# Start-up low-rank factor products spread over four 32-row groups and four PSUM banks, with a second warm-up stage on the tensor engine

A Trainium2 kernel in raw Bass, reviewed for correctness before it was run.

## The reference

~~~python
import numpy as np
import jax
import jax.numpy as jnp
def _softmax(x, axis=-1):
    return jax.nn.softmax(x, axis=axis)
def _gelu(x):
    return jax.nn.gelu(x, approximate=True)
def _silu(x):
    return jax.nn.silu(x)
def _sigmoid(x):
    return jax.nn.sigmoid(x)
def _layernorm(x, axis=-1, eps=1e-05):
    m = jnp.mean(x, axis=axis, keepdims=True)
    v = jnp.var(x, axis=axis, keepdims=True)
    return (x - m) / jnp.sqrt(v + eps)
def _scatter_add(tgt, idx, src, axis=0):
    return tgt.at[idx].add(src)
def _segment_sum(src, seg, n):
    return jax.ops.segment_sum(src, seg, n)
kernel_name = 'mk_adaln_ffn_d1_seqx_r4_67fd82'
def setup_inputs(seed: int=0):
    np.random.seed(seed)
    _w = jnp.asarray
    def _rec_inputs():
        import jax
        import jax.numpy as jnp
        _rk = jax.random.key(seed)
        x = -0.0003929 + 0.9999 * jax.random.normal(jax.random.fold_in(_rk, 1), (2, 1024, 256), jnp.float32)
        _lenS = 1024 - jax.random.randint(jax.random.fold_in(_rk, 7), (2,), 0, max(1, 1024 // 4) + 1, jnp.int32)
        _lenS2 = 1024 - jax.random.randint(jax.random.fold_in(_rk, 8), (2,), 0, max(1, 1024 // 4) + 1, jnp.int32)
        itok_B_0_7 = jax.random.randint(jax.random.fold_in(_rk, 11), (2,), 0, 8, jnp.int32)
        return (x, itok_B_0_7)
    x, itok_B_0_7 = _rec_inputs()
    def _L0_cond_setup():
        import jax, jax.numpy as jnp
        import numpy as np
        B, S, D, F = (32, 128, 256, 1024)
        R_COMMON, R_DOMAIN, E = (16, 16, 8)
        ALPHA = 2.0
        def _expert_lora(x, expert_ids, Wa, Wb):
            Ab = Wa[expert_ids]
            Bb = Wb[expert_ids]
            low = jnp.einsum('bsd,brd->bsr', x, Ab)
            return ALPHA * jnp.einsum('bsr,bor->bso', low, Bb)
        key = jax.random.key(seed)
        ks = jax.random.split(key, 12)
        sd = lambda k, shape: jax.random.normal(k, shape, dtype=jnp.float32) * (1.0 / np.sqrt(shape[-1]))
        return {'hidden_states': jax.random.normal(ks[0], (B, S, D), dtype=jnp.float32), 'expert_ids': jax.random.randint(ks[1], (B,), 0, E, dtype=jnp.int32), 'wi': sd(ks[2], (F, D)), 'wo': sd(ks[3], (D, F)), 'common_wi_a': sd(ks[4], (R_COMMON, D)), 'common_wi_b': sd(ks[5], (F, R_COMMON)), 'common_wo_a': sd(ks[6], (R_COMMON, F)), 'common_wo_b': sd(ks[7], (D, R_COMMON)), 'experts_wi_a': sd(ks[8], (E, R_DOMAIN, D)), 'experts_wi_b': sd(ks[9], (F, R_DOMAIN)) * jnp.ones((E, 1, 1)) * 0.0 + sd(ks[9], (E, F, R_DOMAIN)), 'experts_wo_a': sd(ks[10], (E, R_DOMAIN, F)), 'experts_wo_b': sd(ks[11], (E, D, R_DOMAIN))}
    _L0_cond_all = _L0_cond_setup()
    _L0_cond_in = {k: v for k, v in _L0_cond_all.items() if k in ('wi', 'wo', 'common_wi_a', 'common_wi_b', 'common_wo_a', 'common_wo_b', 'experts_wi_a', 'experts_wi_b', 'experts_wo_a', 'experts_wo_b')}
    del _L0_cond_all
    def _L0_ffn_setup():
        import jax, jax.numpy as jnp
        import numpy as np
        B, T, H = (8, 512, 256)
        F = 1024
        E = 8
        TOP_K = 2
        key = jax.random.key(seed)
        ks = jax.random.split(key, 6)
        s_h = 1.0 / np.sqrt(H)
        s_f = 1.0 / np.sqrt(F)
        return {'hidden_states': jax.random.normal(ks[0], (B, T, H), dtype=jnp.float32), 'gate_w': jax.random.uniform(ks[1], (H, E), minval=-s_h, maxval=s_h, dtype=jnp.float32), 'w1': jax.random.uniform(ks[2], (E, H, F), minval=-s_h, maxval=s_h, dtype=jnp.float32), 'b1': jax.random.uniform(ks[3], (E, F), minval=-s_h, maxval=s_h, dtype=jnp.float32), 'w2': jax.random.uniform(ks[4], (E, F, H), minval=-s_f, maxval=s_f, dtype=jnp.float32), 'b2': jax.random.uniform(ks[5], (E, H), minval=-s_f, maxval=s_f, dtype=jnp.float32)}
    _L0_ffn_all = _L0_ffn_setup()
    _L0_ffn_in = {k: v for k, v in _L0_ffn_all.items() if k in ('gate_w', 'w1', 'b1', 'w2', 'b2')}
    del _L0_ffn_all
    return {'x': x, 'itok_B_0_7': itok_B_0_7, 'L0_cond_wi': _L0_cond_in['wi'], 'L0_cond_wo': _L0_cond_in['wo'], 'L0_cond_common_wi_a': _L0_cond_in['common_wi_a'], 'L0_cond_common_wi_b': _L0_cond_in['common_wi_b'], 'L0_cond_common_wo_a': _L0_cond_in['common_wo_a'], 'L0_cond_common_wo_b': _L0_cond_in['common_wo_b'], 'L0_cond_experts_wi_a': _L0_cond_in['experts_wi_a'], 'L0_cond_experts_wi_b': _L0_cond_in['experts_wi_b'], 'L0_cond_experts_wo_a': _L0_cond_in['experts_wo_a'], 'L0_cond_experts_wo_b': _L0_cond_in['experts_wo_b'], 'L0_ffn_gate_w': _L0_ffn_in['gate_w'], 'L0_ffn_w1': _L0_ffn_in['w1'], 'L0_ffn_b1': _L0_ffn_in['b1'], 'L0_ffn_w2': _L0_ffn_in['w2'], 'L0_ffn_b2': _L0_ffn_in['b2']}
def reference(x, itok_B_0_7, L0_cond_wi, L0_cond_wo, L0_cond_common_wi_a, L0_cond_common_wi_b, L0_cond_common_wo_a, L0_cond_common_wo_b, L0_cond_experts_wi_a, L0_cond_experts_wi_b, L0_cond_experts_wo_a, L0_cond_experts_wo_b, L0_ffn_gate_w, L0_ffn_w1, L0_ffn_b1, L0_ffn_w2, L0_ffn_b2):
    import jax
    import jax.numpy as jnp
    def _L0_cond_ref(hidden_states, expert_ids, wi, wo, common_wi_a, common_wi_b, common_wo_a, common_wo_b, experts_wi_a, experts_wi_b, experts_wo_a, experts_wo_b):
        import jax, jax.numpy as jnp
        import numpy as np
        B, S, D, F = (32, 128, 256, 1024)
        R_COMMON, R_DOMAIN, E = (16, 16, 8)
        ALPHA = 2.0
        def _expert_lora(x, expert_ids, Wa, Wb):
            Ab = Wa[expert_ids]
            Bb = Wb[expert_ids]
            low = jnp.einsum('bsd,brd->bsr', x, Ab)
            return ALPHA * jnp.einsum('bsr,bor->bso', low, Bb)
        x = hidden_states
        hidden_i = jnp.einsum('bsd,fd->bsf', x, wi)
        hidden_i += ALPHA * jnp.einsum('bsr,fr->bsf', jnp.einsum('bsd,rd->bsr', x, common_wi_a), common_wi_b)
        hidden_i += _expert_lora(x, expert_ids, experts_wi_a, experts_wi_b)
        hidden_i = jax.nn.relu(hidden_i)
        hidden_o = jnp.einsum('bsf,df->bsd', hidden_i, wo)
        hidden_o += ALPHA * jnp.einsum('bsr,dr->bsd', jnp.einsum('bsf,rf->bsr', hidden_i, common_wo_a), common_wo_b)
        hidden_o += _expert_lora(hidden_i, expert_ids, experts_wo_a, experts_wo_b)
        return hidden_o
    def _L0_ffn_ref(hidden_states, gate_w, w1, b1, w2, b2):
        import jax, jax.numpy as jnp
        import numpy as np
        B, T, H = (8, 512, 256)
        F = 1024
        E = 8
        TOP_K = 2
        b, t, h = hidden_states.shape
        seq_rep = hidden_states.mean(axis=1)
        router_logits = seq_rep @ gate_w
        probs = jax.nn.softmax(router_logits.astype(jnp.float32), axis=-1)
        top_w, top_i = jax.lax.top_k(probs, TOP_K)
        top_w = top_w / top_w.sum(axis=-1, keepdims=True)
        top_w = top_w.astype(hidden_states.dtype)
        combine = jnp.zeros((b, E), dtype=hidden_states.dtype)
        combine = combine.at[jnp.arange(b)[:, None], top_i].set(top_w)
        out = jnp.zeros_like(hidden_states)
        for e in range(E):
            hmid = jax.nn.gelu(jnp.einsum('bth,hf->btf', hidden_states, w1[e]) + b1[e], approximate=False)
            y = jnp.einsum('btf,fh->bth', hmid, w2[e]) + b2[e]
            out = out + combine[:, e][:, None, None] * y
        return out
    x = x + _L0_ffn_ref(_L0_cond_ref(x, itok_B_0_7, L0_cond_wi, L0_cond_wo, L0_cond_common_wi_a, L0_cond_common_wi_b, L0_cond_common_wo_a, L0_cond_common_wo_b, L0_cond_experts_wi_a, L0_cond_experts_wi_b, L0_cond_experts_wo_a, L0_cond_experts_wo_b), L0_ffn_gate_w, L0_ffn_w1, L0_ffn_b1, L0_ffn_w2, L0_ffn_b2)
    return x
_drawn_inputs = setup_inputs
def setup_inputs(seed=0):
    import zlib
    import numpy as np
    out = dict(_drawn_inputs(seed))
    spreads = {}
    factors = {'L0_ffn_b1': 7.306, 'L0_ffn_b2': 6.188}
    for name, (base, spread) in spreads.items():
        noise = np.random.default_rng([zlib.crc32(name.encode()), seed]).standard_normal(out[name].shape)
        drawn = base * np.exp(spread * noise) if base else spread * noise
        out[name] = jnp.asarray(drawn.astype(out[name].dtype))
    for name, factor in factors.items():
        out[name] = (out[name] * factor).astype(out[name].dtype)
    return out
~~~

## The kernel before

This version passed the check below.

Parts that the change does not touch are left out, as marked.

~~~python
from contextlib import ExitStack
import concourse.bass as bass
from concourse import mybir
F32 = mybir.dt.float32
F32R = mybir.dt.float32r
BF16 = mybir.dt.bfloat16
I32 = mybir.dt.int32
ALU = mybir.AluOpType
ACT = mybir.ActivationFunctionType
AX_X = mybir.AxisListType.X
P = 128
TOK = 512
ALPHA = 2.0
TOP_K = 2
def build(nc, ids, xT, wiT, woT, early, lora, gate, w1, w2, b12, outT):
    D, NTOK = outT.shape
    F = wiT.shape[0] * 2 * P
    E = w1.shape[0]
    NB = ids.shape[1]
    KD = D // P
    FB = F // P
    SEQ = NTOK // NB
    NT = SEQ // TOK
    G = lora.shape[1] // 4
    LR = 3 * G
    assert 4 * G == P and KD == 2 and NT == 2 and NB == 2 and FB == 8 and D == 2 * P
    SETS = FB // 2
    SW = 2 * P
    STAGES = [(0, None), (1, None), (0, 0), (0, 1), (1, 0), (1, 1)]
    NSET = SETS * len(STAGES)
    N_COND = SETS * NB
# ... lines 32 to 37 left out
    GROUP_FIRST = [0, SETS, N_COND, N_COND + TOP_K * SETS]
    GROUP_LAST = [g - 1 for g in GROUP_FIRST[1:]] + [NSET - 1]
    PLAIN = [n for n in range(N_COND) if n not in (SETS, SETS + 1)]
    PLAIN_TILES = [(0, 0), (1, 0), (0, 1), (1, 1)]
    SEVEN_TILES = [(0, 0), (1, 1), (1, 0), (0, 1)]
    SEVEN = ["m1", "m6", "m2", "m7", "m5", "m4", "m3"]
# ... lines 44 to 50 left out
        return sum(7 if seven(n) else 4 for n in range(q))
    def up_count(q, what):
        return ups_before(q) + (SEVEN.index(what) if seven(q) else what) + 1
    S1, S3, S2, S4 = 4, 5, 6, 7
    T1, T3, T2, T4 = 4, 5, 6, 7
    OPERANDS = {"m1": (0, 0), "m2": (2, 2), "m3": (S4, 3), "m4": (3, T4), "m5": (S1, T1), "m6": (S2, T2),
                "m7": (S3, T3)}
    UP_FACTOR_AT = {0: [1], 1: [2], 2: [3, 4], 3: [5], 5: [6], 6: [7]}
    PRODUCTS = []
    for n in range(N_COND):
        ups = [("u", to) for to in UP_FACTOR_AT.get(n, ())]
        PRODUCTS += ups[:1] + [("d", n)] + ups[1:]
    def product_count(side, q):
        return PRODUCTS.index((side, q)) + 1
    def products_to(q):
        return max(product_count("d", q), *(product_count("u", to) for to in UP_FACTOR_AT.get(q, [1])))
    TOTAL_AT = {5: 0, 9: 1}
    LOGITS_AT = {5: 0, 10: 1}
    EXP_AT = {5: 0, 11: 1}
    FIRST_AT = {5: 0, 11: 1}
    SECOND_AT = {6: 0, 11: 1}
    LOGITS_BANK = {5: 1, 10: 0}
    MIX_B2_AT = {13: 0, 20: 1}
    READY_SEQ = [1, 0, 1]
    RAW_HI_AT = {1: [(0, 0), (0, 1)], 9: [(2, 0)], 10: [(2, 1)]}
    RAW_LO_AT = {2: [(0, 0), (0, 1), (0, 2), (0, 3)], 6: [(1, 0), (1, 1), (1, 2), (1, 3)],
                 11: [(2, 0), (2, 1)], 12: [(2, 2), (2, 3)]}
    SUM_AT = {1: [(0, 0), (0, 1)], 2: [(0, 2), (0, 3)], 9: [(2, 0), (2, 1)], 10: [(2, 2), (2, 3)]}
    SUM_HI_AT = {2: [(0, 0), (0, 1)], 12: [(2, 0)], 13: [(2, 1)]}
    SUM_LO_AT = {3: [(0, 0), (0, 1), (0, 2), (0, 3)], 7: [(1, 0), (1, 1), (1, 2), (1, 3)], 13: [(2, 0), (2, 1)], 14: [(2, 2), (2, 3)]}
    LORA_HI_AT = {1: [(0, 4), (1, 0)], 2: [(1, 2), (1, 1)], 3: [(1, 3)], 4: [(1, 4)]}
    NU, ND = 3, 3
    NLOT = SETS + 1
    LOT = 2 * SW
    WARM_UP = 12
    with ExitStack() as ctx:
        def sb(name, shape, dt=F32):
            return ctx.enter_context(nc.sbuf_tensor(name, shape, dt))
        def sem(name):
            return ctx.enter_context(nc.semaphore(name))
        hid_ps = ctx.enter_context(nc.psum_tensor("hid_ps", [P, 4, TOK], F32))
        out_ps = ctx.enter_context(nc.psum_tensor("out_ps", [P, KD * NT, TOK], F32))
        x_sb = sb("x_sb", [P, NB, NT, KD, TOK])
        y_sb = sb("y_sb", [P, KD, SEQ])
        zeros = y_sb[:, 0, 0:TOK // 2].bitcast(BF16)
        t_sum = sb("t_sum", [P, 4, TOK])
        act_hi = sb("act_hi", [P, NB, 8, TOK], F32R)
        act_lo = sb("act_lo", [P, NB, 8, TOK], F32R)
        up_raw = sb("up_raw", [P, NU, 8 * P])
        up_hi = sb("up_hi", [P, NU, 8 * P], F32R)
        up_lo = sb("up_lo", [P, NU, 8 * P], F32R)
        down_raw = sb("down_raw", [P, ND, 2 * D])
        down_hi = sb("down_hi", [P, ND, 2 * D], F32R)
        down_lo = sb("down_lo", [P, ND, 2 * D], F32R)
        lora_first = sb("lora_first", [G, LOT + SW])
        lora_raw = sb("lora_raw", [P, NLOT * LOT])
        lora_st = sb("lora_st", [LR, (NLOT + 2) * LOT], F32R)
        r1_sb = sb("r1_sb", [P, TOK])
        r2_sb = sb("r2_sb", [P, TOK])
        r3_sb = sb("r3_sb", [P, TOK])
        hid_hi = sb("hid_hi", [P, 4, TOK], F32R)
        hid_lo = sb("hid_lo", [P, 4, TOK], F32R)
        gate_sb = sb("gate_sb", [P, KD, E])
        bias_sb = sb("bias_sb", [P, NB, TOP_K, FB + KD])
        tok_sum = sb("tok_sum", [P, NB, NT, KD])
        tok_all = sb("tok_all", [P, NB, KD])
        ones = sb("ones", [P, P], F32R)
        term = sb("term", [P, KD, E])
        term_hi = sb("term_hi", [P, KD, E], F32R)
        term_lo = sb("term_lo", [P, KD, E], F32R)
        rank = sb("rank", [P, E])
        logit = sb("logit", [P, E])
        neg_max = sb("neg_max", [P, 1])
        expo = sb("expo", [P, E])
        exp_sum = sb("exp_sum", [P, 1])
        prob = sb("prob", [P, E])
        key = sb("key", [P, E])
        onehot = sb("onehot", [P, E])
        small = sb("small", [P, 8])
        mix = sb("mix", [P, NB, TOP_K])
        mixed_b2 = sb("mixed_b2", [P, NB, 2, KD])
        chosen = sb("chosen", [P, NB, TOP_K], I32)
        s_zero, s_rank, s_gate, s_out = sem("s_zero"), sem("s_rank"), sem("s_gate"), sem("s_out")
        s_x0 = [sem(f"s_x0{kd}") for kd in range(KD)]
        s_x0b, s_x1 = sem("s_x0b"), sem("s_x1")
        s_lora_first = sem("s_lora_first")
        s_up_raw = [sem(f"s_up_raw{n}") for n in range(NU)]
        s_down_raw = [sem(f"s_down_raw{n}") for n in range(ND)]
        s_lora = [[sem(f"s_lora{b}{i}") for i in range(NLOT)] for b in range(NB)]
# ... lines 140 to 146 left out
        s_x0hi, s_up0hi = sem("s_x0hi"), sem("s_up0hi")
        s_r2, s_r3, s_add, s_hid_lo, s_merge, s_raw_lo, s_sum_lo, s_fin, s_final = (
            sem(n) for n in ("s_r2", "s_r3", "s_add", "s_hid_lo", "s_merge", "s_raw_lo", "s_sum_lo", "s_fin", "s_final"))
        s_up0lo, s_merge0, s_tok = sem("s_up0lo"), sem("s_merge0"), sem("s_tok")
        s_read = sem("s_read")
# ... lines 152 to 157 left out
        def half(b, t):
            return slice(b * SEQ + t * TOK, b * SEQ + (t + 1) * TOK)
        def block(n, width=P):
            return slice(n * width, (n + 1) * width)
        def up_width(q):
            return 8 * P if seven(q) else 4 * P
        def const_at(b):
            return b * 2 * LOT
        def set_at(b, i):
            return const_at(b) + SW if i == 0 else 2 * NB * LOT + (i - 1) * LOT
        def down_factor_at(b, i):
            return const_at(b) + LOT + SW if i == 0 else set_at(b, i) + SW
        def lot_at(b, lot):
            return const_at(b) + lot * LOT if lot < 2 else 2 * NB * LOT + (lot - 2) * LOT
        def lora_lo(eng, b, lot, n):
            is_a = (n == 0) == (lot == 0)
            rows = slice(G, 2 * G) if is_a else slice(2 * G, 3 * G)
            to = slice(lot_at(b, lot) + n * SW, lot_at(b, lot) + (n + 1) * SW)
            raw = slice(lot * LOT + n * SW, lot * LOT + (n + 1) * SW)
            eng.tensor_tensor(lora_st[rows, to], lora_raw[rows, raw], f32(lora_st[rows, to]), ALU.subtract)\
               .then_inc(s_llo[b][lot], 1)
        LORA_HI = [(0, 1), (0, 0), (0, 3), (0, 2)] + [lot for q in sorted(LORA_HI_AT) for lot in LORA_HI_AT[q]]
        def lots_of(side, q):
            i = q % SETS
            own = i + 1 if i else (0 if side == "u" else 1)
            return sorted({0 if side == "u" else 1, own})
        def load_up(eng, q):
            n, i = q % NU, q % SETS
# ... lines 186 to 209 left out
        ENDS = [(0, 0), (1, 0), (0, 1), (1, 1)]
        FINAL = [(0, 0, slice(0, TOK)), (1, 0, slice(0, TOK)), (0, 1, slice(0, TOK)),
# ... lines 212 to 220 left out
        def _(eng):
            def number(ap):
                return eng.value_load(ap, min_val=0, max_val=E - 1)
            def load_lora(b, lot, e):
                if b:
                    eng.wait_ge(s_llo[0][lot], 2)
                cols = block(lot, LOT)
                eng.dma_start(lora_raw[:, cols], lora[bass.ds(e, 1), :, cols].rearrange("e r c -> (e r) c"))\
                   .then_inc(s_lora[b][lot], 16)
# ... lines 230 to 237 left out
            e = number(ids[0:1, 0:1])
            eng.dma_start(lora_first[:, :], early[bass.ds(e, 1), :, :].rearrange("e r c -> (e r) c"))\
               .then_inc(s_lora_first, 16)
            load_x0(eng, 1)
            eng.dma_start(x_sb[:, 0, 1, :, :], xT[0, :, 1, :, :]).then_inc(s_x0b, 16)
# ... lines 243 to 291 left out
        def _(eng):
            for e in range(E):
                ins = eng.memset(rank[:, e:e + 1], float(E - e))
            ins.then_inc(s_rank, 1)
            sums = [0]
            def weight_sums(q):
                w, n = up_raw[:, q % NU, :], q % NU
                if cond(q):
                    eng.wait_ge(s_merge, product_count("u", q))
                else:
                    eng.wait_ge(s_up_raw[n], 16 * (q // NU + 1))
                eng.tensor_tensor(w[:, block(S3)], w[:, block(0)], w[:, block(1)], ALU.subtract)
                eng.tensor_tensor(w[:, block(S1)], w[:, block(1)], w[:, block(3)], ALU.add).then_inc(s_sums, 1)
                sums[0] += 1
                eng.wait_ge(s_sums, sums[0])
                eng.tensor_tensor(w[:, block(S2)], w[:, block(S1)], w[:, block(0)], ALU.subtract).then_inc(s_sums, 1)
                sums[0] += 1
                eng.wait_ge(s_sums, sums[0])
                eng.tensor_tensor(w[:, block(S4)], w[:, block(2)], w[:, block(S2)], ALU.subtract).then_inc(s_sums, 1)
                sums[0] += 1
            def up_low(q):
                n = q % NU
                eng.wait_ge(s_up_hi, q)
                for at in range(0, up_width(q), 4 * P):
                    cols = slice(at, at + 4 * P)
                    ins = eng.tensor_tensor(up_lo[:, n, cols], up_raw[:, n, cols], f32(up_hi[:, n, cols]), ALU.subtract)
                ins.then_inc(s_up_lo, 1)
            def down_low(q):
                n = q % ND
# ... lines 321 to 433 left out
        def _(eng):
# ... lines 435 to 440 left out
            def lora_high(b, lot):
                eng.wait_ge(s_lora[b][lot], 16)
                if b and lot >= 2:
                    eng.wait_ge(s_prod, product_count("d", lot - 1))
                eng.activation(lora_st[:, block(0, LOT).start + lot_at(b, lot):lot_at(b, lot) + LOT],
                               lora_raw[0:LR, block(lot, LOT)], ACT.Copy).then_inc(s_lhi, 1)
            def up0_high(kd):
                eng.wait_ge(s_merge0, kd + 1)
                cols = block(kd, SW)
                eng.activation(up_hi[:, 0, cols], up_raw[:, 0, cols], ACT.Copy).then_inc(s_up0hi, 1)
            def up_high(q):
# ... lines 452 to 454 left out
                else:
                    eng.wait_ge(s_merge, product_count("u", q))
                if q >= NU:
                    eng.wait_ge(s_up, ups_before(q - NU + 1))
                eng.activation(up_hi[:, n, 0:up_width(q)], up_raw[:, n, 0:up_width(q)], ACT.Copy).then_inc(s_up_hi, 1)
            def down_high(q):
                n = q % ND
                if cond(q):
                    eng.wait_ge(s_merge, product_count("d", q))
                else:
                    eng.wait_ge(s_down_raw[n], 16 * (q // ND + 1))
# ... lines 466 to 501 left out
            def cond_out(b, t):
# ... lines 503 to 507 left out
                for kd in range(KD):
                    eng.activation(y_sb[:, kd, t * TOK:(t + 1) * TOK], out_ps[:, kd * NT + t, :], ACT.Copy,
                                   accum_out=tok_sum[:, b, t, kd:kd + 1]).then_inc(s_y, 1)
            def raw_high(p, kd):
# ... lines 512 to 623 left out
        def _(eng):
# ... lines 625 to 631 left out
            def up_product(q, w, a, bank, start, stop, low_ready=None, onto=False):
                b, n = seq_of(q), q % NU
                return three(hid_ps[:, bank, :], (up_hi[:, n, block(w)], up_lo[:, n, block(w)]),
                             (act_hi[:, b, a, :], act_lo[:, b, a, :]), start, stop, low_ready, onto)
            def bank_free(q, bank):
# ... lines 637 to 640 left out
                if bank == 0 and 0 < q <= N_COND and seven(q - 1):
                    eng.wait_ge(s_merge, products_to(q - 1))
                if bank == 3 and 1 <= q < N_COND and not seven(q):
                    eng.wait_ge(s_merge, products_to(q))
            def operands(q):
                eng.wait_ge(s_up_hi, q)
# ... lines 647 to 651 left out
            def first_pair(t):
                for kd in range(KD):
                    eng.wait_ge(s_x0hi, t * KD + kd + 1)
                    eng.wait_ge(s_up0hi, kd + 1)
                    for f in range(2):
                        w = up_hi[:, 0, block(kd * 2 + f)]
                        eng.matmul(hid_ps[:, 2 * t + f, :], w, act_hi[:, 0, kd * NT + t, :], start=(kd == 0), stop=False)
                    eng.wait_ge(s_x0lo[kd][t], 1)
                    for f in range(2):
                        w = up_hi[:, 0, block(kd * 2 + f)]
                        eng.matmul(hid_ps[:, 2 * t + f, :], w, act_lo[:, 0, kd * NT + t, :], start=False, stop=False)
                for f in range(2):
                    for kd in range(KD):
                        eng.wait_ge(s_up0lo, kd + 1)
                        ins = eng.matmul(hid_ps[:, 2 * t + f, :], up_lo[:, 0, block(kd * 2 + f)],
                                         act_hi[:, 0, kd * NT + t, :], start=False, stop=(kd == KD - 1))
                    ins.then_inc(s_up, 1)
            def plain_tile(q, j):
                f, t = PLAIN_TILES[j]
                bank_free(q, j)
                for kd in range(KD):
                    ins = up_product(q, kd * 2 + f, kd * NT + t, j, kd == 0, kd == KD - 1,
                                     first_low(q) if j + kd == 0 else None)
                ins.then_inc(s_up, 1)
            def one_of_seven(q, what, bank, start):
                if start:
                    bank_free(q, bank)
                up_product(q, *OPERANDS[what], bank, start, True, first_low(q) if what == "m1" else None,
                           onto=not start).then_inc(s_up, 1)
            def down_pair(q, j, kd, low_ready=None):
# ... lines 682 to 684 left out
                mine = [m for m in range(4) if tiles(q)[m][1] == t]
                return three(out_ps[:, bank, :], (down_hi[:, n, cols], down_lo[:, n, cols]),
                             (hid_hi[:, j, :], hid_lo[:, j, :]), q in GROUP_FIRST and j == mine[0],
                             q in GROUP_LAST and j == mine[1], low_ready)
            def out_free(q, j):
                g, t = GROUP_FIRST.index(q), tiles(q)[j][1]
                if g == 0:
                    eng.wait_ge(s_merge0, KD)
                    eng.wait_ge(s_merge, product_count("d", 0))
                elif g <= NB:
                    eng.wait_ge(s_y, NT * KD * (g - 1) + KD * (t + 1))
                else:
                    eng.wait_ge(s_fin, KD * (t + 1))
            def down(q, j):
                if q < 0:
                    return
                eng.wait_ge(s_hid_lo, 4 * q + j + 1)
                if j == 0:
                    eng.wait_ge(s_down_hi, q + 1)
                if q in GROUP_FIRST:
                    out_free(q, j)
                for kd in range(KD):
                    ins = down_pair(q, j, kd, (s_down_lo, q + 1) if j + kd == 0 else None)
                ins.then_inc(s_down, 1)
            def last_downs():
                q = NSET - 1
                eng.wait_ge(s_down_lo, q + 1)
                for j in (0, 2):
                    eng.wait_ge(s_hid_lo, 4 * q + j + 1)
                    for kd in range(KD):
                        ins = down_pair(q, j, kd)
                        if j == 2:
                            ins.then_inc(s_done, 1)
                for kd in range(KD):
                    for j in (1, 3):
                        if kd == 0:
                            eng.wait_ge(s_hid_lo, 4 * q + j + 1)
                        ins = down_pair(q, j, kd)
                    ins.then_inc(s_done, 1)
            def raw_up_factor(q, *outs):
                eng.wait_ge(s_lora_first, 16)
                own = block(1 + q, SW)
                for kd in range(KD):
                    ins = eng.matmul(outs[kd], lora_first[:, block(kd)], lora_first[:, own], start=True, stop=True)
                    if q == 0:
                        ins.then_inc(s_prod0, 1)
                if q:
                    ins.then_inc(s_prod, 1)
            def up_factor(q, *outs):
                b, i = seq_of(q), q % SETS
                for lot in lots_of("u", q):
                    eng.wait_ge(s_llo[b][lot], 2)
                for kd in range(KD):
                    at = const_at(b) + kd * P
                    ins = eng.matmul(outs[kd], lora_st[:, at:at + P],
                                     lora_st[:, set_at(b, i):set_at(b, i) + SW], start=True, stop=True)
                ins.then_inc(s_prod, 1)
            def down_factor(q, out):
                b, i = seq_of(q), q % SETS
                for lot in lots_of("d", q):
                    eng.wait_ge(s_llo[b][lot], 2)
                for f in range(2):
                    at = down_factor_at(b, i) + f * P
                    ins = eng.matmul(out[:, block(f, D)], lora_st[:, at:at + P],
                                     lora_st[:, const_at(b) + LOT:const_at(b) + LOT + D], start=True, stop=True)
                ins.then_inc(s_prod, 1)
            def factors_to(q):
                bank = 0 if seven(q) else 3
                return hid_ps[:, bank, :], (s_hid_lo, 4 * q + 1 if seven(q) else 4 * q)
            def next_up_factor(q):
                bank, free = factors_to(q)
                for to in UP_FACTOR_AT.get(q, ())[:1]:
                    eng.wait_ge(*free)
                    up_factor(to, bank[:, 0:SW], bank[:, SW:2 * SW])
            def next_down_factor(q):
                if q < N_COND:
                    bank, free = factors_to(q)
                    if q in UP_FACTOR_AT:
                        eng.wait_ge(s_merge, product_count("u", UP_FACTOR_AT[q][0]))
                    else:
                        eng.wait_ge(*free)
                    down_factor(q, bank)
            def later_up_factor(q):
                bank, _ = factors_to(q)
                for to in UP_FACTOR_AT.get(q, ())[1:]:
                    eng.wait_ge(s_merge, product_count("d", q))
                    up_factor(to, bank[:, 0:SW], bank[:, SW:2 * SW])
            def router_logits(q):
                if q not in LOGITS_AT:
                    return
                b, bank = LOGITS_AT[q], LOGITS_BANK[q]
                if bank == 0:
                    eng.wait_ge(s_hid_lo, 4 * q + 1)
                else:
                    eng.wait_ge(s_ones, 1)
                    eng.wait_ge(s_r2, sevens_before(q) + 1)
                eng.wait_ge(s_term_hi, b + 1)
                eng.matmul(hid_ps[:, bank, 0:KD * E], ones[:, :], term_hi[:, :, :].rearrange("p k e -> p (k e)"),
                           start=True, stop=True)
                eng.wait_ge(s_term_lo, b + 1)
                eng.matmul(hid_ps[:, bank, KD * E:2 * KD * E], ones[:, :], term_lo[:, :, :].rearrange("p k e -> p (k e)"),
                           start=True, stop=True).then_inc(s_logit, 1)
            def warm_up(count):
                for _ in range(count):
                    eng.matmul(hid_ps[:, 0, :], zeros[:, 0:P], zeros, start=True, stop=True)
            eng.wait_ge(s_zero, 1)
            warm_up(WARM_UP)
            raw_up_factor(0, out_ps[:, 0, 0:SW], out_ps[:, 1, 0:SW])
            raw_up_factor(1, out_ps[:, 2, 0:SW], out_ps[:, 2, SW:2 * SW])
            first_pair(0)
            first_pair(1)
            down_factor(0, out_ps[:, 3, :])
            for q in range(1, NSET):
                operands(q)
                if seven(q):
                    one_of_seven(q, "m1", 0, True)
                    one_of_seven(q, "m6", 1, True)
                    down(q - 1, 0)
                    eng.wait_ge(s_r1, sevens_before(q) + 1)
                    one_of_seven(q, "m2", 0, False)
                    one_of_seven(q, "m7", 2, True)
                    down(q - 1, 1)
                    if cond(q):
                        router_logits(q)
                    one_of_seven(q, "m5", 3, True)
                    if cond(q):
                        next_up_factor(q)
                    eng.wait_ge(s_r3, sevens_before(q) + 1)
                    one_of_seven(q, "m4", 2, False)
                    if not cond(q):
                        router_logits(q)
                    down(q - 1, 2)
                    if cond(q):
                        next_down_factor(q)
                    eng.wait_ge(s_add, 3 * sevens_before(q) + 1)
                    one_of_seven(q, "m3", 3, False)
                    down(q - 1, 3)
                else:
                    plain_tile(q, 0)
                    if q > 1:
                        down(q - 1, 0)
                        next_up_factor(q)
                        plain_tile(q, 1)
                    else:
                        plain_tile(q, 1)
                        down(q - 1, 0)
                        next_up_factor(q)
                    down(q - 1, 1)
                    next_down_factor(q)
                    plain_tile(q, 2)
                    later_up_factor(q)
                    down(q - 1, 2)
                    plain_tile(q, 3)
                    down(q - 1, 3)
            last_downs()
        @program.vector
        def _(eng):
            def lora_low(b, lot):
                eng.wait_ge(s_lhi, LORA_HI.index((b, lot)) + 1)
                for n in range(2):
                    lora_lo(eng, b, lot, n)
            def merge0(kd):
                if kd == 0:
                    eng.wait_ge(s_up_raw[0], 16)
                eng.wait_ge(s_prod0, kd + 1)
                cols = block(kd, SW)
                eng.scalar_tensor_tensor(out=up_raw[:, 0, cols], in0=out_ps[:, kd, 0:SW], scalar=ALPHA,
                                         in1=up_raw[:, 0, cols], op0=ALU.mult, op1=ALU.add).then_inc(s_merge0, 1)
            def up0_low(kd):
                eng.wait_ge(s_up0hi, kd + 1)
                cols = block(kd, SW)
                eng.tensor_tensor(up_lo[:, 0, cols], up_raw[:, 0, cols], f32(up_hi[:, 0, cols]),
                                  ALU.subtract).then_inc(s_up0lo, 1)
            def merge_up(q, bank):
                w = up_raw[:, q % NU, 0:4 * P]
                eng.wait_ge(s_up_raw[q % NU], 16 * (q // NU + 1))
                eng.wait_ge(s_prod, product_count("u", q))
                eng.scalar_tensor_tensor(out=w, in0=bank, scalar=ALPHA, in1=w, op0=ALU.mult, op1=ALU.add)\
                   .then_inc(s_merge, 1)
            def merge_down(q, bank):
                w = down_raw[:, q % ND, :]
                eng.wait_ge(s_down_raw[q % ND], 16 * (q // ND + 1))
                eng.wait_ge(s_prod, product_count("d", q))
                eng.scalar_tensor_tensor(out=w, in0=bank, scalar=ALPHA, in1=w, op0=ALU.mult, op1=ALU.add)\
                   .then_inc(s_merge, 1)
            def hid_low(q, j):
                eng.wait_ge(s_hid_hi, 4 * q + j + 1)
                if cond(q):
                    scalar, op = 0.0, ALU.max
                else:
                    scalar, op = mix[:, seq_of(q), pick_of(q):pick_of(q) + 1], ALU.mult
                eng.scalar_tensor_tensor(out=hid_lo[:, j, :], in0=hid_ps[:, j, :], scalar=scalar,
                                         in1=f32(hid_hi[:, j, :]), op0=op, op1=ALU.subtract).then_inc(s_hid_lo, 1)
            def second_sum(q):
                n = sevens_before(q)
                if n and cond(q):
                    eng.wait_ge(s_add, 3 * n)
                eng.wait_ge(s_r1, n + 1)
                eng.wait_ge(s_up, up_count(q, "m6"))
                eng.tensor_tensor(r2_sb[:, :], hid_ps[:, 1, :], r1_sb[:, :], ALU.add).then_inc(s_r2, 1)
            def third_sum(q):
                n = sevens_before(q)
                eng.wait_ge(s_r2, n + 1)
                eng.wait_ge(s_up, up_count(q, "m7"))
                eng.tensor_tensor(r3_sb[:, :], hid_ps[:, 2, :], r2_sb[:, :], ALU.add).then_inc(s_r3, 1)
            def tile_sum(q, j):
                n = sevens_before(q)
                if j == 1:
                    eng.wait_ge(s_r3, n + 1)
                eng.wait_ge(s_up, up_count(q, {1: "m5", 2: "m4", 3: "m3"}[j]))
                addend, bank = (r3_sb, 3) if j == 1 else (r2_sb, j)
                eng.tensor_tensor(hid_ps[:, j, :], hid_ps[:, bank, :], addend[:, :], ALU.add).then_inc(s_add, 1)
            def result(b, t):
# ... lines 898 to 900 left out
                for kd in range(KD):
                    eng.scalar_tensor_tensor(out=x_sb[:, b, t, kd, :], in0=out_ps[:, kd * NT + t, :],
                                             scalar=mixed_b2[:, b, 1, kd:kd + 1], in1=x_sb[:, b, t, kd, :],
                                             op0=ALU.add, op1=ALU.add).then_inc(s_fin, 1)
            links = [0]
            def link(ins):
                links[0] += 1
                ins.then_inc(s_route, 1)
                eng.wait_ge(s_route, links[0])
            max1, key1, max2, key2, inv, pair, inv_pair = (small[:, i:i + 1] for i in range(7))
# ... lines 911 to 935 left out
                    eng.wait_ge(s_rank, 1)
                pick(b, 0, max1, key1)
            def router_second(b):
                link(eng.tensor_scalar(onehot[:, :], rank[:, :], key1, None, ALU.is_equal))
                link(eng.scalar_tensor_tensor(out=prob[:, :], in0=onehot[:, :], scalar=-2.0, in1=prob[:, :],
                                              op0=ALU.mult, op1=ALU.add))
                pick(b, 1, max2, key2)
            def router_shares(b):
                link(eng.tensor_tensor(pair, max1, max2, ALU.add))
                link(eng.reciprocal(inv_pair, pair))
                eng.tensor_tensor(mix[:, b, 0:1], max1, inv_pair, ALU.mult).then_inc(s_mix, 1)
                eng.tensor_tensor(mix[:, b, 1:2], max2, inv_pair, ALU.mult).then_inc(s_mix, 1)
            def mix_b2(b):
                eng.wait_ge(s_mix, TOP_K * (b + 1))
                for k in range(TOP_K):
                    eng.wait_ge(s_bias[b][k], 16)
                eng.tensor_scalar(mixed_b2[:, b, 0, :], bias_sb[:, b, 0, FB:FB + KD], mix[:, b, 0:1], None,
                                  ALU.mult).then_inc(s_b2, 1)
                eng.wait_ge(s_b2, 2 * b + 1)
                eng.scalar_tensor_tensor(out=mixed_b2[:, b, 1, :], in0=bias_sb[:, b, 1, FB:FB + KD],
                                         scalar=mix[:, b, 1:2], in1=mixed_b2[:, b, 0, :],
                                         op0=ALU.mult, op1=ALU.add).then_inc(s_b2, 1)
            def one_low(table, q, n, low):
                for p, m in table.get(q, ())[n:n + 1]:
                    low(eng, p, m)
            eng.memset(zeros, 0.0).then_inc(s_zero, 1)
            eng.wait_ge(s_zero, 1)
            eng.tensor_scalar(ones[:, :], y_sb[:, 0, 0:P], 0.0, 1.0, ALU.mult, ALU.add).then_inc(s_ones, 1)
            merge0(0)
            merge0(1)
            up0_low(0)
            up0_low(1)
            x0_low(eng, 1, 0)
            x0_low(eng, 0, 1)
            merge_up(1, out_ps[:, 2, :])
            x0_low(eng, 1, 1)
            lora_low(0, 1)
            hid_low(0, 0)
            hid_low(0, 1)
            merge_down(0, out_ps[:, 3, :])
            hid_low(0, 2)
            hid_low(0, 3)
            lora_low(0, 3)
            for q in range(1, N_COND):
                if seven(q):
                    second_sum(q)
                    hid_low(q - 1, 3)
                    third_sum(q)
                    hid_low(q, 0)
                    if q in LOGITS_AT:
                        router_start(q)
                        router_max(LOGITS_AT[q])
                    tile_sum(q, 1)
                    for to in UP_FACTOR_AT.get(q, ()):
                        merge_up(to, hid_ps[:, 0, :])
                    tile_sum(q, 2)
                    hid_low(q, 1)
                    merge_down(q, hid_ps[:, 0, :])
                    tile_sum(q, 3)
                    hid_low(q, 2)
                    if q in FIRST_AT:
                        router_softmax(FIRST_AT[q])
                        router_first(FIRST_AT[q])
                    continue
                if q > 1:
                    hid_low(q - 1, 3)
                if q in SECOND_AT:
                    router_second(SECOND_AT[q])
                one_low(SUM_LO_AT, q, 0, sum_low)
                if q < 4:
                    one_low(RAW_LO_AT, q, 0, raw_low)
                for to in UP_FACTOR_AT.get(q, ())[:1]:
                    merge_up(to, hid_ps[:, 3, :])
                hid_low(q, 0)
                if q in SECOND_AT:
# ... lines 1011 to 1015 left out
                for to in UP_FACTOR_AT.get(q, ())[1:]:
                    merge_up(to, hid_ps[:, 3, :])
                one_low(RAW_LO_AT, q, 2, raw_low)
                one_low(SUM_LO_AT, q, 2, sum_low)
# ... lines 1020 to 1045 left out
                    result(0, 0)
                hid_low(q, 1)
                tile_sum(q, 3)
                hid_low(q, 2)
                if q in SECOND_AT:
                    router_second(SECOND_AT[q])
                    router_shares(SECOND_AT[q])
            hid_low(NSET - 1, 3)
            for n, (kd, t, cols) in enumerate(FINAL):
                x = x_sb[:, NB - 1, t, kd, cols]
                eng.wait_ge(s_done, ENDS.index((kd, t)) + 1)
                eng.scalar_tensor_tensor(out=x, in0=out_ps[:, kd * NT + t, cols],
                                         scalar=mixed_b2[:, NB - 1, 1, kd:kd + 1], in1=x,
                                         op0=ALU.add, op1=ALU.add).then_inc(s_final, 1)
def kernel(**inputs):
    import numpy as np
    import concourse.bacc as bacc
    from concourse.bass_utils import run_bass_kernel_spmd
    a = {name: np.asarray(v) for name, v in inputs.items()}
    x = a["x"]
    NB, S, D = x.shape
    E, _, F = a["L0_ffn_w1"].shape
    SW = 2 * P
    def t(v):
        return np.swapaxes(v, -1, -2)
    def factors(common, own):
        rows = np.concatenate([np.broadcast_to(common, (E,) + common.shape), own], axis=1)
        return np.concatenate([rows] * 4, axis=1)
    def up_sets(w):
        w = w.reshape(w.shape[:-2] + (D // P, P, F // SW, SW))
        return np.moveaxis(w, -2, -4).swapaxes(-3, -2).reshape(w.shape[:-4] + (F // SW, P, D // P * SW))
    def down_sets(w):
        w = w.reshape(w.shape[:-2] + (F // SW, SW // P, P, D))
        return w.swapaxes(-3, -2).reshape(w.shape[:-4] + (F // SW, P, SW // P * D))
    up_a = factors(a["L0_cond_common_wi_a"], a["L0_cond_experts_wi_a"])
    up_b = factors(t(a["L0_cond_common_wi_b"]), t(a["L0_cond_experts_wi_b"]))
    down_b = factors(t(a["L0_cond_common_wo_b"]), t(a["L0_cond_experts_wo_b"]))
    down_a = factors(a["L0_cond_common_wo_a"], a["L0_cond_experts_wo_a"])
    lots = [up_a, up_b[:, :, 0:SW], down_b, down_a[:, :, 0:SW]]
    for at in range(SW, F, SW):
        lots += [up_b[:, :, at:at + SW], down_a[:, :, at:at + SW]]
    arrays = {
        "ids": a["itok_B_0_7"].reshape(1, NB),
        "xT": x.reshape(NB, S // TOK, TOK, D // P, P).transpose(0, 4, 1, 3, 2),
        "wiT": up_sets(t(a["L0_cond_wi"])),
        "woT": down_sets(t(a["L0_cond_wo"])),
        "early": np.concatenate([up_a, up_b[:, :, 0:2 * SW]], axis=2)[:, 0:up_a.shape[1] // 4],
        "lora": np.concatenate(lots, axis=2),
        "gate": a["L0_ffn_gate_w"],
        "w1": up_sets(a["L0_ffn_w1"]),
        "w2": down_sets(a["L0_ffn_w2"]),
        "b12": np.concatenate([t(a["L0_ffn_b1"].reshape(E, F // P, P)), t(a["L0_ffn_b2"].reshape(E, D // P, P))],
                              axis=2),
    }
    nc = bacc.Bacc("TRN2", target_bir_lowering=False, num_devices=1)
    given, args = {}, []
    for name, v in arrays.items():
        v = np.ascontiguousarray(v)
        given[f"in_{name}"] = v
        args.append(nc.dram_tensor(f"in_{name}", v.shape, mybir.dt.from_np(v.dtype), kind="ExternalInput").ap())
    outT = nc.dram_tensor("outT", (D, NB * S), F32, kind="ExternalOutput").ap()
    build(nc, *args, outT)
    r = run_bass_kernel_spmd(nc, [given], core_ids=[0])
    return t(r.results[0]["outT"]).reshape(NB, S, D)
~~~

## The change

The first two weight sets need the product of the low-rank up factors before their matmuls can start. The change stacks the four (set, half) factor pairs on the four 32-partition groups of `lora_first`, so one 128-partition load brings them and the four fp32 matmuls use different row groups of the array and different PSUM banks. The second set's product now lies across `out_ps` banks 2 and 3, so its merge reads a two-bank view, and the first down factor waits until bank 3 has been read. Two further warm-up matmuls, released when the load's semaphore is almost full, keep the array active until the factors land.

~~~diff
--- before.py
+++ after.py
@@ -81,9 +81,9 @@
     LORA_HI_AT = {1: [(0, 4), (1, 0)], 2: [(1, 2), (1, 1)], 3: [(1, 3)], 4: [(1, 4)]}
     NU, ND = 3, 3
     NLOT = SETS + 1
     LOT = 2 * SW
-    WARM_UP = 12
+    WARM_UP, LATE_WARM_UP = 12, 2
     with ExitStack() as ctx:
         def sb(name, shape, dt=F32):
             return ctx.enter_context(nc.sbuf_tensor(name, shape, dt))
         def sem(name):
@@ -101,9 +101,9 @@
         up_lo = sb("up_lo", [P, NU, 8 * P], F32R)
         down_raw = sb("down_raw", [P, ND, 2 * D])
         down_hi = sb("down_hi", [P, ND, 2 * D], F32R)
         down_lo = sb("down_lo", [P, ND, 2 * D], F32R)
-        lora_first = sb("lora_first", [G, LOT + SW])
+        lora_first = sb("lora_first", [P, P + SW])
         lora_raw = sb("lora_raw", [P, NLOT * LOT])
         lora_st = sb("lora_st", [LR, (NLOT + 2) * LOT], F32R)
         r1_sb = sb("r1_sb", [P, TOK])
         r2_sb = sb("r2_sb", [P, TOK])
@@ -722,11 +722,11 @@
                         ins = down_pair(q, j, kd)
                     ins.then_inc(s_done, 1)
             def raw_up_factor(q, *outs):
                 eng.wait_ge(s_lora_first, 16)
-                own = block(1 + q, SW)
                 for kd in range(KD):
-                    ins = eng.matmul(outs[kd], lora_first[:, block(kd)], lora_first[:, own], start=True, stop=True)
+                    rows = block(KD * q + kd, G)
+                    ins = eng.matmul(outs[kd], lora_first[rows, 0:P], lora_first[rows, P:P + SW], start=True, stop=True)
                     if q == 0:
                         ins.then_inc(s_prod0, 1)
                 if q:
                     ins.then_inc(s_prod, 1)
@@ -788,12 +788,15 @@
                 for _ in range(count):
                     eng.matmul(hid_ps[:, 0, :], zeros[:, 0:P], zeros, start=True, stop=True)
             eng.wait_ge(s_zero, 1)
             warm_up(WARM_UP)
+            eng.wait_ge(s_lora_first, 14)
+            warm_up(LATE_WARM_UP)
             raw_up_factor(0, out_ps[:, 0, 0:SW], out_ps[:, 1, 0:SW])
-            raw_up_factor(1, out_ps[:, 2, 0:SW], out_ps[:, 2, SW:2 * SW])
+            raw_up_factor(1, out_ps[:, 2, 0:SW], out_ps[:, 3, 0:SW])
             first_pair(0)
             first_pair(1)
+            eng.wait_ge(s_merge, product_count("u", 1))
             down_factor(0, out_ps[:, 3, :])
             for q in range(1, NSET):
                 operands(q)
                 if seven(q):
@@ -856,8 +859,10 @@
                 eng.tensor_tensor(up_lo[:, 0, cols], up_raw[:, 0, cols], f32(up_hi[:, 0, cols]),
                                   ALU.subtract).then_inc(s_up0lo, 1)
             def merge_up(q, bank):
                 w = up_raw[:, q % NU, 0:4 * P]
+                if q == 1:
+                    w = w.rearrange("p (k c) -> p k c", c=SW)
                 eng.wait_ge(s_up_raw[q % NU], 16 * (q // NU + 1))
                 eng.wait_ge(s_prod, product_count("u", q))
                 eng.scalar_tensor_tensor(out=w, in0=bank, scalar=ALPHA, in1=w, op0=ALU.mult, op1=ALU.add)\
                    .then_inc(s_merge, 1)
@@ -966,9 +971,9 @@
             up0_low(0)
             up0_low(1)
             x0_low(eng, 1, 0)
             x0_low(eng, 0, 1)
-            merge_up(1, out_ps[:, 2, :])
+            merge_up(1, out_ps[:, 2:4, 0:SW])
             x0_low(eng, 1, 1)
             lora_low(0, 1)
             hid_low(0, 0)
             hid_low(0, 1)
@@ -1076,8 +1081,9 @@
         return np.moveaxis(w, -2, -4).swapaxes(-3, -2).reshape(w.shape[:-4] + (F // SW, P, D // P * SW))
     def down_sets(w):
         w = w.reshape(w.shape[:-2] + (F // SW, SW // P, P, D))
         return w.swapaxes(-3, -2).reshape(w.shape[:-4] + (F // SW, P, SW // P * D))
+    G = P // 4
     up_a = factors(a["L0_cond_common_wi_a"], a["L0_cond_experts_wi_a"])
     up_b = factors(t(a["L0_cond_common_wi_b"]), t(a["L0_cond_experts_wi_b"]))
     down_b = factors(t(a["L0_cond_common_wo_b"]), t(a["L0_cond_experts_wo_b"]))
     down_a = factors(a["L0_cond_common_wo_a"], a["L0_cond_experts_wo_a"])
@@ -1088,9 +1094,10 @@
         "ids": a["itok_B_0_7"].reshape(1, NB),
         "xT": x.reshape(NB, S // TOK, TOK, D // P, P).transpose(0, 4, 1, 3, 2),
         "wiT": up_sets(t(a["L0_cond_wi"])),
         "woT": down_sets(t(a["L0_cond_wo"])),
-        "early": np.concatenate([up_a, up_b[:, :, 0:2 * SW]], axis=2)[:, 0:up_a.shape[1] // 4],
+        "early": np.concatenate([np.concatenate([up_a[:, 0:G, k * P:(k + 1) * P], up_b[:, 0:G, u * SW:(u + 1) * SW]],
+                                                axis=2) for u in range(2) for k in range(D // P)], axis=1),
         "lora": np.concatenate(lots, axis=2),
         "gate": a["L0_ffn_gate_w"],
         "w1": up_sets(a["L0_ffn_w1"]),
         "w2": down_sets(a["L0_ffn_w2"]),
~~~

## The check

The check is the build for the chip, then a run in the instruction-level simulator with its race detector on. The run must end, and the outputs must be finite and agree with the reference within bounds. The ways it can end:

A. it passes
B. a data race: two accesses to the same memory (SBUF, PSUM or DRAM) that nothing orders, a PSUM bank conflict among them
C. a semaphore race: a wait that different increments can meet, or an increment or clear that is not ordered with a wait and can change what the wait sees
D. deadlock or hang: instructions wait on each other for ever, whether the build finds the cycle, the simulator stops, or the run times out
E. NaN or inf turns up in an output or on the way
F. wrong values: finite, but they differ from the reference by more than the check allows
G. a read of memory that was never written or still holds another tile's data, or an access out of bounds
H. the build refuses the kernel: no space, an operand or instruction that the hardware rules do not allow, or a check of the builder such as low-precision accumulation
I. the chip stops the program with an error

## The review, before the run

**PSUM bank 3 of `out_ps`.** This is the new hazard. `raw_up_factor(1, out_ps[:, 2, 0:SW], out_ps[:, 3, 0:SW])` writes bank 3, `merge_up(1, out_ps[:, 2:4, 0:SW])` reads it on the vector engine, and `down_factor(0, out_ps[:, 3, :])` overwrites it.
- The write-to-read edge is `s_prod`. `PRODUCTS` begins `("u", 1), ("d", 0)`, so the merge waits for 1, which the kd = 1 matmul posts. Matmuls finish in program order, so kd = 0 is covered too.
- The read-to-overwrite edge is the added `eng.wait_ge(s_merge, product_count("u", 1))`, which is 1 and is posted by that merge.
- `merge_down(0)` waits for `s_prod` 2. The first real `down` waits for `s_merge0` = 2 and `s_merge` = 2 in `out_free`, covering all four banks.

**Deadlock through the new wait.** On the vector engine, `merge_up(1)` comes before `x0_low(eng, 1, 1)`, and the latter feeds `first_pair(1)`. The merge needs only `s_up_raw[1]` and `s_prod` 1, both independent of `first_pair`. The operations ahead of it need `s_zero`, `s_up_raw[0]`, `s_prod0`, `s_up0hi` and `s_x0hi`, which follows the x loads. There is no cycle.

**Row tiles and banks.** The Trainium skill's PSUM page says different row tiles must not write one bank at once. The four products go to banks 0, 1, 2 and 3, so the old sharing of bank 2 is gone. `merge0` reads banks 0 and 1 while the tensor engine writes 2 and 3.

**Layout.** `early` concatenates over `u`, then `k`, so group 2u + k holds A half k beside B set u. The matmul takes `block(KD * q + kd, G)`, the same index. Each group is 32 rows of 128 + 256 = 384 columns. The host array is [E, 128, 384] and `lora_first` is `[P, P + SW]` = [128, 384], so the load fills every byte. Both operands of each matmul start at the same partition. The products are those of the old code, with the same K = 32.

**Merge shapes.** `w` is [128, 512] rearranged to [128, 2, 256], and `out_ps[:, 2:4, 0:SW]` is [128, 2, 256]. Column k·256 + c meets bank 2 + k, column c, which is the old order. Set 1's up factor is merged only here: the loop starts at q = 1 and `UP_FACTOR_AT` lists set 1 only under key 0.

**Late warm-up.** It writes `hid_ps` bank 0 and reads `zeros`, after `s_zero` and ahead of `first_pair` on the same engine. `cond_out` writes `y_sb` only much later, behind the downs. SBUF use falls from 3072 to 1536 bytes per partition.

**The partial semaphore wait.** `eng.wait_ge(s_lora_first, 14)` is below the DMA's full 16. The Trainium skill's DMA page says an intermediate count does not tell which bytes have landed. Nothing reads `lora_first` on the strength of this wait: the two warm-ups use `zeros`, and `raw_up_factor` still opens with `eng.wait_ge(s_lora_first, 16)`. One DMA feeds the semaphore in the shown code, so a single +16 or sixteen +1 steps both satisfy 14. A detector that treats the sixteen steps as separate unordered increments could object.

**Start partition 96.** The kd = 1 product of set 1 uses rows 96:128 with no explicit tile position. The Trainium skill's tensor engine page allows 0, 32, 64 and 96 and describes four 32-row tiles. A stricter builder could refuse 96.

**Numerics.** These are the same fp32 products and the same ALPHA merge.

The place that deserves the least trust is the wait for 14, followed by the start at partition 96. Neither breaks a data dependence.

A 66%, B 4%, C 12%, D 2%, E 1%, F 2%, G 1%, H 11%, I 1%

Forecast: A.

## The result

The version failed with a semaphore race.

~~~text
SemaphoreRace: PE (I-1439) waits for semaphore $108 s_lora_first >= 14, which can be met part-way through SP (I-67) (incremented it to 16): on hardware the wait may pass before all of it has landed.
~~~

## The repair

A later version passed the same check. Against the failing version:

~~~diff
--- before.py
+++ after.py
@@ -76,19 +76,19 @@
     RAW_LO_AT = {2: [(0, 0), (0, 1), (0, 2), (0, 3)], 6: [(1, 0), (1, 1), (1, 2), (1, 3)],
                  11: [(2, 0), (2, 1)], 12: [(2, 2), (2, 3)]}
     SUM_AT = {1: [(0, 0), (0, 1)], 2: [(0, 2), (0, 3)], 9: [(2, 0), (2, 1)], 10: [(2, 2), (2, 3)]}
     SUM_HI_AT = {2: [(0, 0), (0, 1)], 12: [(2, 0)], 13: [(2, 1)]}
     SUM_LO_AT = {3: [(0, 0), (0, 1), (0, 2), (0, 3)], 7: [(1, 0), (1, 1), (1, 2), (1, 3)], 13: [(2, 0), (2, 1)], 14: [(2, 2), (2, 3)]}
     LORA_HI_AT = {1: [(0, 4), (1, 0)], 2: [(1, 2), (1, 1)], 3: [(1, 3)], 4: [(1, 4)]}
     NU, ND = 3, 3
     NLOT = SETS + 1
     LOT = 2 * SW
-    WARM_UP, LATE_WARM_UP = 12, 2
+    WARM_UP = 14
     with ExitStack() as ctx:
         def sb(name, shape, dt=F32):
             return ctx.enter_context(nc.sbuf_tensor(name, shape, dt))
         def sem(name):
             return ctx.enter_context(nc.semaphore(name))
         hid_ps = ctx.enter_context(nc.psum_tensor("hid_ps", [P, 4, TOK], F32))
         out_ps = ctx.enter_context(nc.psum_tensor("out_ps", [P, KD * NT, TOK], F32))
         x_sb = sb("x_sb", [P, NB, NT, KD, TOK])
         y_sb = sb("y_sb", [P, KD, SEQ])
@@ -783,20 +783,18 @@
                            start=True, stop=True)
                 eng.wait_ge(s_term_lo, b + 1)
                 eng.matmul(hid_ps[:, bank, KD * E:2 * KD * E], ones[:, :], term_lo[:, :, :].rearrange("p k e -> p (k e)"),
                            start=True, stop=True).then_inc(s_logit, 1)
             def warm_up(count):
                 for _ in range(count):
                     eng.matmul(hid_ps[:, 0, :], zeros[:, 0:P], zeros, start=True, stop=True)
             eng.wait_ge(s_zero, 1)
             warm_up(WARM_UP)
-            eng.wait_ge(s_lora_first, 14)
-            warm_up(LATE_WARM_UP)
             raw_up_factor(0, out_ps[:, 0, 0:SW], out_ps[:, 1, 0:SW])
             raw_up_factor(1, out_ps[:, 2, 0:SW], out_ps[:, 3, 0:SW])
             first_pair(0)
             first_pair(1)
             eng.wait_ge(s_merge, product_count("u", 1))
             down_factor(0, out_ps[:, 3, :])
             for q in range(1, NSET):
                 operands(q)
                 if seven(q):
~~~

## Which parts matter

Each of these was run through the same check:

- only the part of the repair at lines 792 to 793 (from `eng.wait_ge(s_lora_first, 14)`) of the failing version: passed the check

## Why

The fault is one added line on the tensor engine: `eng.wait_ge(s_lora_first, 14)`.

In the shown code one DMA feeds that semaphore. It is the load into `lora_first[:, :]` from `early`, ending in `.then_inc(s_lora_first, 16)`. The tool names it as SP (I-67) and says it took the semaphore to 16. The semaphore has only two settled values, 0 before the load and 16 after it.

The threshold 14 lies strictly between the two. A DMA's 16 is not one step: the engines that share the transfer each post their own increment as their part lands. A wait for 14 can therefore pass while the same DMA still has parts in flight. That is what the message says: the wait "can be met part-way through SP (I-67) (incremented it to 16)".

The order on the tensor engine is `warm_up(WARM_UP)`, the wait for 14, `warm_up(LATE_WARM_UP)`, then `raw_up_factor(0, ...)`. The last of these opens with `eng.wait_ge(s_lora_first, 16)`. The full wait does stand before the first read of `lora_first`, but it does not excuse the earlier one. The message is about the threshold of that wait, not about a read of the buffer. No loop is involved; the line runs once.

The repair does three things:
- It deletes `eng.wait_ge(s_lora_first, 14)`. The message names this wait, and with it gone the only wait on the semaphore in the lines shown is the one for 16.
- It deletes `warm_up(LATE_WARM_UP)`. Those two matmuls read `zeros` and write `hid_ps` bank 0; they touch no semaphore.
- It sets `WARM_UP = 14`, which moves the two warm-ups to the front. This has nothing to do with the fault: the run that changed only lines 792 to 793 kept 12 warm-ups and passed.

Removing the partial wait is a cure, not a way round the check. In the lines shown, no wait on `s_lora_first` is left that the unfinished DMA can meet, and the reads stay behind the full count. The cost is that the late warm-ups no longer start near the arrival of the load; the effect on time is not shown.

Deleting the wait alone, with the late warm-up call kept, would be the smallest change the message supports. The partial run removed both lines together, so it does not separate them; the message does, since it names the wait.

The same passing run keeps the rest of the change: the 128-row `lora_first`, the operands starting at partition 96, the two-bank `merge_up(1, out_ps[:, 2:4, 0:SW])` and the new wait on `s_merge`. The check has nothing against those.

## On a chip

By the code shown, no wrong data would follow: only `warm_up(LATE_WARM_UP)`, which reads `zeros`, runs on the strength of the wait for 14, and every read of `lora_first` stays behind the wait for 16. The DMA page cited in the review says an intermediate count does not tell which bytes have landed, so a read placed between the two waits could get stale bytes. This rests on that page and the code; no run on a chip is shown.

## The review in hindsight

The review found the line, called it the place of least trust and even described how a detector might object, but gave C 12% and forecast A.

The step that stopped short, though true as far as it goes, is: "One DMA feeds the semaphore in the shown code, so a single +16 or sixteen +1 steps both satisfy 14." That shows the wait will end. It does not show that the wait has one meaning, and case C asks the second question.

"Nothing reads `lora_first` on the strength of this wait" closed the data hazard, and the review let that count heavily against the semaphore hazard too. It saw that a detector might object to the wait itself, but left case C at 12%.

The code was enough to decide: `.then_inc(s_lora_first, 16)` against a threshold of 14, which is not a multiple of 16. The DMA page that the review cited also gives the rule in plain form: wait for multiples of 16.

The doubts about partition 96 and the bank 3 handover were worked out soundly; the version that passed keeps both.

## What to carry to other kernels

Check the threshold of every wait on a DMA semaphore against the totals its DMAs can leave: where an unfinished DMA can meet the wait, with increments of 16 the threshold must be a multiple of 16. Here the checker rejected a value in between even though the instructions between it and the full wait touched none of the DMA's data. For such a wait a multiple of 16 is needed, but it is not enough by itself where several DMAs in flight share the semaphore. Look for such waits where a change uses a load's progress as a timing signal, as with late warm-up work. Asking whether the data is safe and asking whether the wait has one meaning are two questions, and both need an answer.
